# A change to a kernel

A Trainium2 kernel in raw Bass. Each change is traced through the code before it is run; then its result is given, and at the end why.

## The inputs

From the reference program:

~~~python
kernel_name = 'mk_gnn_ffn_d2_gnn_r8_a59c07'
~~~

The reference program's inputs, by name, type and shape:

~~~text
x: float32 [6250, 256]
src: int32 [206250]
dst: int32 [206250]
L0_gnn_W: float32 [256, 256]
L0_gnn_b: float32 [256]
L0_gnn_gamma: float32 [256]
L0_gnn_beta: float32 [256]
L0_ffn_router_w: float32 [8, 256]
L0_ffn_w1: float32 [8, 256, 256]
L0_ffn_b1: float32 [8, 256]
L0_ffn_w2: float32 [8, 256, 256]
L0_ffn_b2: float32 [8, 256]
L1_gnn_W: float32 [256, 256]
L1_gnn_a_src: float32 [4, 64]
L1_gnn_a_dst: float32 [4, 64]
L1_gnn_bias_gat: float32 [256]
L1_gnn_W_res: float32 [256, 256]
L1_gnn_b_res: float32 [256]
L1_gnn_gamma: float32 [256]
L1_gnn_beta: float32 [256]
L1_ffn_gate_w: float32 [256, 8]
L1_ffn_gate_b: float32 [8]
L1_ffn_w1: float32 [8, 256, 1024]
L1_ffn_b1: float32 [8, 1024]
L1_ffn_w2: float32 [8, 1024, 256]
L1_ffn_b2: float32 [8, 256]
~~~

## The kernel

This version passes the check below. Parts that the changes do not touch are left out, as marked.

~~~python
from contextlib import ExitStack
import concourse.bass as bass
from concourse import mybir
ALU = mybir.AluOpType
ACT = mybir.ActivationFunctionType
AX_X = mybir.AxisListType.X
F32 = mybir.dt.float32
BF16 = mybir.dt.bfloat16
I32 = mybir.dt.int32
U32 = mybir.dt.uint32
P = 128
NODES = 6250
D = 256
KC = D // P
NB = -(-NODES // P)
TAIL = NODES - (NB - 1) * P
EDGES = 206250
T = 2
GROUP = T * P
NG = -(-EDGES // GROUP)
NGP = NG + 1
HCH = 16
ECOLS = -(-EDGES // (P * HCH)) * HCH
PAD_DST = 8191
STEPS = NG + NB - 1
W = 16
SPW = W // T
NW = -(-STEPS // SPW)
STEPS4 = NW * SPW
SQ = -(-STEPS4 // P)
BANK = 512
H = 4
C = D // H
HW_ = C + 1
RW = H * HW_
RA = RW + H
WH = W * H
MASK = 3 * P + 2
LN_EPS = 1e-5
# ... lines 40 to 45 stand in the diff
    def __init__(self, eng, sem):
        self.eng, self.sem, self.base = eng, sem, 0
        self.i, self.per, self.k = 0, None, 0
    def begin(self, i=0, per=None):
        assert self.k == 0
        self.i, self.per, self.k = i, per, 0
    def link(self, ins):
        self.k += 1
        ins.then_inc(self.sem, 1)
        self.eng.wait_ge(self.sem, self.i * (self.per or 0) + (self.base + self.k))
    def link_after(self, ins, between):
        self.k += 1
        ins.then_inc(self.sem, 1)
        if between is not None:
            between()
        self.eng.wait_ge(self.sem, self.i * (self.per or 0) + (self.base + self.k))
    def note(self, ins):
# ... lines 63 to 71 left out
    def end(self, trips=1):
        assert self.per is None or self.k == self.per, (self.k, self.per)
        self.base += self.k * trips
        self.i, self.per, self.k = 0, None, 0
def at_least(eng, sem, n):
    if not isinstance(n, int) or n > 0:
        eng.wait_ge(sem, n)
def starts_of(nc, eng, g, first, count, n):
    row = g["rank_of_step"][0:1, n, bass.ds(first, count)]
    scale = (RA, 3 * H)[n]
    _, values = nc.values_load_multi_w_load_instructions(
        row, engines=[eng.engine], min_val=0, max_val=(NB - 1) * scale,
        skip_runtime_bounds_check_because="a rank of at most NB - 1, times the width of one")
    return values
def rows_of(nc, eng, g, i, count, n):
    _, values = nc.values_load_multi_w_load_instructions(
        g["block_of_rank"][0:1, n, bass.ds(i, count)], engines=[eng.engine], min_val=0, max_val=(NB - 1) * (P, D)[n],
        skip_runtime_bounds_check_because="a block number of at most NB - 1, times the width of one")
# ... lines 90 to 92 left out
def tile_at(t, i, width):
    return t[:, bass.ds(i * width, width)]
# ... lines 95 to 100 left out
def memory(nc, ctx, phase, spent=None):
    def sb(name, shape, dt=F32):
        return ctx.enter_context(nc.sbuf_tensor(f"{phase}_{name}", shape, dt))
    def ps(name, width):
        return ctx.enter_context(nc.psum_tensor(f"{phase}_{name}", [P, 512], F32))[:, 0:width]
    def sem(name):
        made = ctx.enter_context(nc.semaphore(f"{phase}_{name}"))
        if spent is not None:
            spent.append(made)
        return made
    return sb, ps, sem
def start_phase(nc, a, g):
    with ExitStack() as ctx:
        sb, ps, sem = memory(nc, ctx, "start", g["spent"])
# ... lines 115 to 118 left out
        assert SETS * SET == NB and EDGES % GROUP and 0 < LAST <= P
        iota_f = sb("iota_f", [P, SQ * P])
        pidx_i = sb("pidx_i", [P, 1], I32)
        pidx = sb("pidx", [P, 1])
        spos_i = sb("spos_i", [P, SQ], I32)
        spos = sb("spos", [P, SQ])
        nid_i = sb("nid_i", [P, NB], I32)
        nid = sb("nid", [P, NB])
        last_i = sb("last_i", [P, SQ], I32)
        digit_i = sb("digit_i", [P, 2, SQ], I32)
# ... lines 129 to 151 left out
        grp_i = sb("grp_i", [P, SQ], I32)
# ... lines 153 to 155 left out
        reach_i = sb("reach_i", [P, NB], I32)
# ... lines 157 to 161 left out
        dst_s = sb("dst_s", [P, SQ, GROUP + 1], I32)
        src_s = sb("src_s", [P, SQ, GROUP], I32)
        work = [sb(f"work{k}", [P, 3, GROUP]) for k in range(2)]
        masks = sb("masks", [P, SQ * T, MASK], BF16)
        drow = sb("drow", [P, SQ, GROUP], BF16)
        ends = sb("ends", [P, 2, SQ * T])
# ... lines 168 to 181 left out
        with ExitStack() as counted:
            deg_rows = [counted.enter_context(nc.sbuf_tensor(f"start_deg_rows{k}", [P, SET, GROUP + 1], I32)) for k in range(2)]
# ... lines 184 to 200 left out
        edge_ps = ps("edge_ps", T * P).rearrange("p (t e) -> p t e", t=T)
# ... lines 202 to 207 left out
        w_loaded = sem("w_loaded")
        x_in = [sem(f"x_in{k}") for k in range(SETS)]
        consts = sem("consts")
        hot_ready = sem("hot_ready")
        groups_counted = sem("groups_counted")
        groups_ready = sem("groups_ready")
        keys_ready = sem("keys_ready")
        keys_spread = sem("keys_spread")
        within_ready = sem("within_ready")
        blocks_counted = sem("blocks_counted")
        groups_known = sem("groups_known")
        blocks_known = sem("blocks_known")
        reach_known = sem("reach_known")
        edges_in, *deg_in = g["row_fetches"]
        deg_used = sem("deg_used")
        work_ready = sem("work_ready")
        edges_turned = sem("edges_turned")
# ... lines 225 to 230 stand in the diff
        w_ready = sem("w_ready")
        var_ready = sem("var_ready")
        root_ready = sem("root_ready")
        scales_ready = sem("scales_ready")
        xn_ready = sem("xn_ready")
        xn_turned = sem("xn_turned")
        xn_t_ready = sem("xn_t_ready")
        rows_ready = sem("rows_ready")
        rows_kept = sem("rows_kept")
        reach_ready = sem("reach_ready")
        degrees = sem("degrees")
        dinv_ready = sem("dinv_ready")
        high_ready = sem("high_ready")
        parts_ready = sem("parts_ready")
        rows_out = [sem(f"rows_out{k}") for k in range(DEEP)]
        block = ctx.enter_context(nc.Block())
        def cuts(n):
            return [slice(c, min(c + BANK, n)) for c in range(0, n, BANK)]
        @block.gpsimd
        def _(pool):
# ... lines 251 to 255 left out
            for q in range(SQ):
                for out, arr in ((dst_s[:, q, :], a["dst_rows"]), (src_s[:, q, :], a["src"])):
                    nc.gpsimd.indirect_dma_start(
                        out=out, out_offset=None, in_=arr[:, :],
                        in_offset=bass.IndirectOffsetOnAxis(ap=grp_i[:, q:q + 1], axis=0)).then_inc(edges_in, 16)
            pool.wait_ge(reach_known, 1)
            for b in range(NB):
                m, i = divmod(b, SET)
                if i == 0:
                    at_least(pool, deg_used, m - 1)
                nc.gpsimd.indirect_dma_start(
                    out=deg_rows[m % 2][:, i, :], out_offset=None, in_=a["dst_rows"][:, :],
                    in_offset=bass.IndirectOffsetOnAxis(ap=reach_i[:, b:b + 1], axis=0)).then_inc(deg_in[m % 2], 16)
        @block.sync
        def _(sp):
            sp.wait_ge(pads_ready, 1)
            with nc.allow_non_contiguous_dma(reason="the last destination of each group"):
                sp.dma_start(last_i[:, 0:SQ - 1], a["dst"][0:(SQ - 1) * P, GROUP - 1:GROUP].rearrange("(q p) one -> p (q one)", p=P)
                             ).then_inc(last_in, 16)
                sp.dma_start(last_i[0:LAST, SQ - 1:SQ], a["dst"][(SQ - 1) * P:NGP, GROUP - 1:GROUP]).then_inc(last_in, 16)
            sp.dma_start(w_in[:, :, :], a["L0_gnn_W"].rearrange("(o p) k -> p o k", p=P)).then_inc(w_loaded, 16)
            sp.wait_ge(blocks_known, 1)
# ... lines 278 to 283 stand in the diff
                sp.wait_ge(masks_ready, 1)
                sp.dma_start(g["masks"].rearrange("(q p t) c -> p q t c", p=P, t=T),
                             masks[:, :, :].rearrange("p (q t) c -> p q t c", t=T)).then_inc(masks_out, 16)
                sp.dma_start(g["drow"].rearrange("(q p) e -> p q e", p=P), drow[:, :, :]).then_inc(masks_out, 16)
                for n in range(2):
                    sp.dma_start(g["ends"][n, 1:1 + SQ * P * T].rearrange("(q p t) -> p q t", p=P, t=T),
                                 ends[:, n, :].rearrange("p (q t) -> p q t", t=T)).then_inc(masks_out, 16)
                sp.wait_ge(masks_out, 16 * 6)
                for n in range(2):
                    row = g["ends"][n, 0:NW * W].rearrange("(w t) -> w t", t=W)
                    sp.dma_start(span[:, n, 0:W], row).then_inc(span_in, 16)
                    tail = g["ends"][n, W:W + NW * W].rearrange("(w t) -> w t", t=W)
                    sp.dma_start(span[:, n, W:W + 2], tail[:, 0:2]).then_inc(span_in, 16)
            sp.wait_ge(flags_ready, 1)
            sp.dma_start(g["flags"][:, :], head_flags[:, :, :, :].rearrange("w n h t -> w (n h t)")).then_inc(masks_out, 16)
            for m in range(SETS):
                for i, at in enumerate(rows_of(nc, sp, g, m * SET, SET, 0), m * SET):
                    sp.wait_ge(parts_ready, i + 1)
                    sp.dma_start(g["table0"][bass.ds(at, P), :], parts[i % DEEP][:, :, :].rearrange("p s d -> p (s d)")
                                 ).then_inc(rows_out[i % DEEP], 16)
# ... lines 304 to 309 stand in the diff
            ch = Chain(dve, own)
            v.memset(last_i[:, SQ - 1:SQ], PAD_DST).then_inc(pads_ready, 1)
            v.memset(zero_row[:, :], 0.0)
            v.memset(masks[:, :, 0:1], NEG)
            v.memset(masks[:, :, P:P + 2], NEG)
            v.memset(g["ones"][:, :], 1.0)
            v.memset(ones_b[:, :], 1.0)
            v.memset(reach_next[:, :, :], 0.0)
            v.memset(g["eps"][:, :], LN_EPS).then_inc(consts, 1)
            dve.wait_ge(iotas, 4)
            ch.link(v.tensor_copy(pidx[:, :], pidx_i[:, :]))
            ch.link(v.tensor_copy(iota_f[:, :], iota_i))
            v.tensor_scalar(g["upper"][:, :], iota_f[:, 0:P], pidx[:, 0:1], None, ALU.is_ge).then_inc(consts, 1)
            dve.wait_ge(last_in, 32)
            v.tensor_scalar(digit_i[:, 0, :], last_i[:, :], P - 1, None, ALU.bitwise_and)
            ch.link(v.tensor_scalar(digit_i[:, 1, :], last_i[:, :], 7, None, ALU.logical_shift_right))
            ch.link(v.tensor_copy(digit[:, :, :], digit_i[:, :, :]))
# ... lines 327 to 369 left out
            for n, scale in enumerate((P, D)):
# ... lines 371 to 376 left out
            for k, c in enumerate(cuts(SQ * P)):
                for n, scale in enumerate((RA, 3 * H)):
# ... lines 379 to 400 left out
            def edge_work(q):
                at_least(dve, edges_turned, 3 * (q - 1))
                ds_, nx_ = dst_s[:, q, 0:GROUP], dst_s[:, q, 1:GROUP + 1]
                v.tensor_copy(work[q % 2][:, 0, :], src_s[:, q, :])
# ... lines 405 to 407 left out
            def tile_masks():
                for q in range(SQ):
                    d3 = dst_s[:, q, 0:GROUP].rearrange("p (t e) -> p t e", t=T)
                    m = masks[:, q * T:(q + 1) * T, :]
                    v.tensor_copy(ends[:, 0, q * T:(q + 1) * T], d3[:, :, 0])
                    v.tensor_copy(ends[:, 1, q * T:(q + 1) * T], d3[:, :, P - 1])
                    v.tensor_tensor(m[:, :, 1:P], d3[:, :, 1:P], d3[:, :, 0:P - 1], ALU.not_equal)
                    v.tensor_tensor(m[:, :, P + 2:2 * P + 2], d3, d3[:, :, 0:1].broadcast_to([P, T, P]), ALU.not_equal)
                    v.tensor_tensor(m[:, :, 2 * P + 2:3 * P + 2], d3, d3[:, :, P - 1:P].broadcast_to([P, T, P]), ALU.not_equal)
# ... lines 417 to 436 left out
            dve.wait_ge(edges_in, 32 * SQ)
# ... lines 438 to 476 left out
        def _(act):
# ... lines 478 to 482 left out
            def keep_edges(n):
                q, arr = divmod(n, 3)
                act.wait_ge(edges_turned, n + 1)
                out = g["edges"][arr][:, q * P * T:(q + 1) * P * T].rearrange("e (s t) -> e t s", t=T)
# ... lines 487 to 500 left out
            def scaled(i):
                at_least(act, rows_out[i % DEEP], 16 * (i // DEEP))
                rows = tile_at(g["acc"], i, RA)[:, 0:D]
                s.activation(parts[i % DEEP][:, 0, :], rows, ACT.Copy, scale=g["dinv"][:, i:i + 1])
                s.activation(rows, rows, ACT.Copy, scale=g["dinv"][:, i:i + 1]).then_inc(high_ready, 1)
# ... lines 506 to 510 left out
            for i in range(NB + 2):
                m, at = divmod(i, SET)
# ... lines 513 to 520 left out
                if at in EDGES_AT and m < SQ:
                    keep_edges(3 * m + EDGES_AT.index(at))
# ... lines 523 to 529 left out
        def _(pe):
# ... lines 531 to 555 left out
            for k, c in enumerate(cuts(SQ * P)):
# ... lines 557 to 564 left out
            def rows(i):
# ... lines 566 to 570 left out
            def turn_edges(n):
                q, arr = divmod(n, 3)
                pe.wait_ge(work_ready, q + 1)
                at_least(pe, edges_kept, n)
                for tt in range(T):
# ... lines 576 to 578 left out
            assert SQ == SETS
            for i in range(NB + 1):
                if i < NB:
                    turn(i)
                if i:
                    rows(i - 1)
                m, at = divmod(i, SET)
                if at in EDGES_AT and m < SQ:
                    turn_edges(3 * m + EDGES_AT.index(at))
# ... lines 588 to 595 left out
def emit_stats(nc, dve, ch, xf, pitch, stats, mean, var, half, var_ready):
    v = nc.vector
    with dve.Fori(0, NB) as i:
        v.bn_stats(stats[:, bass.ds(i * 6, 6)], xf[:, bass.ds(i * pitch, D)])
# ... lines 600 to 607 left out
def flow_phase(nc, a, g):
    with ExitStack() as ctx:
        sb, ps, sem = memory(nc, ctx, "flow")
        RING = 14
        AHEAD = 7
# ... lines 613 to 615 left out
        NA = RW + H
        LAPS = STEPS // LAP
        assert LAP % RING == 0 and LAP % (2 * AHEAD) == 0 and STARTS[2] * 2 == LAP
        assert all((LAP * q + at) * NB >= STEPS * (PER * q + c) for q in range(LAPS + 1) for c, at in enumerate(STARTS))
        assert LAPS * PER == NB - 1 and STEPS - LAPS * LAP <= STARTS[1]
        index = g["edges"][0]
        rows = [sb(f"rows{k}", [P, T, 3 * D], BF16) for k in range(RING)]
        onehot = [sb(f"onehot{k}", [P, AHEAD * T, P], BF16) for k in range(2)]
# ... lines 624 to 633 left out
        node = sb("node", [P, D])
# ... lines 635 to 664 left out
        row = [sb(f"row{k}", [P, RW]) for k in range(2)]
# ... lines 666 to 676 left out
        rows_in = [sem(f"rows_in{k}") for k in range(RING)]
        onehot_ready = sem("onehot_ready")
        summed = sem("summed")
# ... lines 680 to 723 left out
        def _(pool):
            for n in range(STEPS):
                at_least(pool, summed, n - RING + 1)
                for t in range(T):
                    nc.gpsimd.indirect_dma_start(
                        out=rows[n % RING][:, t, :], out_offset=None, in_=g["table0"][:, :],
                        in_offset=bass.IndirectOffsetOnAxis(ap=index[:, n * T + t:n * T + t + 1], axis=0)
                        ).then_inc(rows_in[n % RING], 16)
# ... lines 732 to 734 left out
        def _(sp):
            with nc.allow_non_contiguous_dma(reason="rows broadcast"):
# ... lines 737 to 754 left out
            def load(n, c):
# ... lines 756 to 759 left out
                sp.dma_start(x_blk[k][:, :], a["x"][bass.ds(at, P), :]).then_inc(x_loaded[k], 16)
            def store(b, c):
# ... lines 762 to 764 left out
                sp.dma_start(g["table1"][bass.ds(at, P), :], row[k % 2][:, :]).then_inc(rows_out[k % 2], 16)
                sp.wait_ge(res_ready, b + 1)
                sp.dma_start(g["x_mid"][bass.ds(at, P), :], x_blk[k][:, :]).then_inc(x_out[k % 2], 16)
                sp.dma_start(g["residual"][bass.ds(at, P), :], res[k % 2][:, :]).then_inc(rows_out[k % 2], 16)
            def lap(j):
                for c, _, _, n in quarters(j):
# ... lines 771 to 780 left out
        def _(dve):
            v = nc.vector
            ch = Chain(dve, own)
            def onehots(w, k):
                at_least(dve, summed, (w - 1) * AHEAD)
                dst = tile_at(g["edges"][1], w, AHEAD * T).unsqueeze(2).broadcast_to([P, AHEAD * T, P])
                v.tensor_tensor(onehot[k][:, :, :], iota_ps[:, :].unsqueeze(1).broadcast_to([P, AHEAD * T, P]), dst,
                                ALU.is_equal).then_inc(onehot_ready, 1)
            def add(step, i, at):
                into = g["acc"][:, bass.ds(at, D)]
                dve.wait_ge(summed, step + 1)
                at_least(dve, added, step)
                v.tensor_tensor(into, sum_ps[i % 2][:, :], into, ALU.add).then_inc(added, 1)
            def prepare_weights():
                dve.wait_ge(loaded, 16 * NLOAD)
                v.tensor_scalar(down[:, :], g["iota"][:, 0:E], -1.0, float(E), ALU.mult, ALU.add)
                heads = w_aug[:, :, 0:RW].rearrange("p c (h n) -> p c h n", n=HW_)
# ... lines 798 to 808 left out
                for c in range(KC):
                    ins = v.reduce_sum(w_aug[:, c, RW:NA], prod[:, c, :].rearrange("p (h n) -> p h n", h=H), AX_X)
# ... lines 811 to 818 left out
            def from_sums(n):
                ch.link(v.scalar_tensor_tensor(node[:, :], tile_at(g["acc"], n, RA)[:, 0:D], g["dinv"][:, bass.ds(n, 1)],
                                               bias[:, :], ALU.mult, ALU.add))
                norm_stats(0, node[:, :])
            def normed(n):
                rooted(0, n)
                ch.link(v.tensor_scalar(node[:, :], node[:, :], mv[:, 0, 0:1], rstd[:, 0:1], ALU.subtract, ALU.mult))
                ch.link(v.tensor_tensor(node[:, :], node[:, :], gamma[:, :], ALU.mult))
                ch.note(v.tensor_tensor(node[:, :], node[:, :], beta[:, :], ALU.add))
            def joined(n, k):
                ch.settle()
                dve.wait_ge(x_loaded[k], (n - k) * (16 // PER) + 16)
                ch.link(v.scalar_tensor_tensor(node[:, :], node[:, :], 0.0, x_blk[k][:, :], ALU.max, ALU.add))
                norm_stats(1, node[:, :])
            def token(n, k):
                rooted(1, n)
                v.tensor_scalar(xn[:, :], node[:, :], mv[:, 1, 0:1], rstd[:, 1:2], ALU.subtract, ALU.mult).then_inc(xn_ready, 1)
                dve.wait_ge(xn_ready, n + 1)
                ch.link(v.tensor_tensor(x_blk[k][:, :], node[:, :], xn[:, :], ALU.add))
# ... lines 838 to 885 left out
            def piece(s, n, c):
# ... lines 887 to 915 left out
                if s in (9, 11, 13, 14, 16) and x:
                    add_y(n - 1, kx, (9, 11, 13, 14, 16).index(s) + 3)
            def lap(j):
# ... lines 919 to 921 left out
                for c, at, length, n in quarters(j):
                    for s in range(length):
                        i = at + s
                        step = j * LAP + i
                        if whole or step < STEPS:
                            if i % AHEAD == 0:
                                starts = starts_of(nc, dve, g, step, AHEAD, 0)
                                if whole or step + AHEAD < STEPS:
                                    onehots(j * (LAP // AHEAD) + (i // AHEAD + 1), (i // AHEAD + 1) % 2)
                            add(step, i, starts[i % AHEAD])
# ... lines 932 to 944 left out
            part = [g["dst_parts"][:, :].rearrange("p (b n h) -> p b n h", n=3, h=H)[:, :, n, :] for n in range(3)]
            ch.link(v.tensor_copy(part[0], dst))
            ch.link(v.tensor_tensor(left[:, :, :], dst, part[0], ALU.subtract))
            ch.link(v.tensor_copy(part[1], left[:, :, :]))
            v.tensor_tensor(part[2], left[:, :, :], part[1], ALU.subtract)
        @block.scalar
        def _(act):
# ... lines 952 to 980 left out
            def table_row(n, k):
# ... lines 982 to 984 left out
                heads = y_ps[0][:, 0:RW].rearrange("p (h n) -> p h n", n=HW_)
                st = tile_at(g["state"], n, 2 * H)
                s.copy(st[:, 0:H], y_ps[0][:, RW:NA])
                s.copy(st[:, H:2 * H].unsqueeze(2), heads[:, :, C:HW_])
                s.copy(row[k % 2][:, :], y_ps[0][:, 0:RW]).then_inc(rows_ready, 1)
            def lap(j):
                for c, _, _, n in quarters(j):
# ... lines 992 to 1024 left out
        def _(pe):
            t = nc.tensor
            def sums(j, i):
                step = j * LAP + i
                pe.wait_ge(rows_in[i % RING], j * (LAP // RING * 16 * T) + (i // RING + 1) * (16 * T))
                if i % AHEAD == 0:
                    pe.wait_ge(onehot_ready, j * (LAP // AHEAD) + (i // AHEAD + 1))
                at_least(pe, added, step - 1)
                for u in range(T):
                    for part in range(3):
                        ins = t.matmul(sum_ps[i % 2][:, :], onehot[i // AHEAD % 2][:, i % AHEAD * T + u, :],
                                       rows[i % RING][:, u, part * D:(part + 1) * D],
                                       start=(u == 0 and part == 0), stop=(u == T - 1 and part == 2))
                ins.then_inc(summed, 1)
# ... lines 1039 to 1117 left out
            def lap(j):
                for c, at, length, n in quarters(j):
                    for s in range(length):
                        if not isinstance(j, int) or j * LAP + at + s < STEPS:
# ... lines 1122 to 1124 left out
                        if isinstance(j, int) and j == 0 and c == 2 and s == 0:
                            pe.wait_ge(aug_ready, 1)
                        piece(s, n, c)
            laps(pe, lap)
def gat_steps_phase(nc, a, g):
    with ExitStack() as ctx:
        sb, ps, sem = memory(nc, ctx, "gat_steps")
        RING = 4
        BANKS = 3
        TICKS = 3
        STAGES = 9
        Q = 4
        QT = W // Q
        index = g["edges"][0]
        rows = [sb(f"rows{k}", [P, W, RA]) for k in range(RING)]
        onehot = [sb(f"onehot{k}", [P, W, P]) for k in range(2)]
        onehot_t = sb("onehot_t", [P, W * P], BF16)
# ... lines 1142 to 1147 stand in the diff
        with_left = sb("with_left", [WH, P])
        seg_max = sb("seg_max", [WH, P])
        left_in = sb("left_in", [1, H, W])
        right_in = sb("right_in", [1, H, W])
        carry = sb("carry", [1, 2, H, W])
        open_max = [sb(f"open_max{k}", [1, H]) for k in range(2)]
        dst_parts = [sb(f"dst_parts{k}", [P, SPW, 3 * H], BF16) for k in range(2)]
        dst_term = sb("dst_term", [P, W, H])
        z1 = sb("z1", [P, W, H])
        z2 = sb("z2", [P, W, H])
        z3 = sb("z3", [P, W, H])
        z4 = sb("z4", [P, W, H])
        arg = [sb(f"arg{k}", [P, W, H]) for k in range(2)]
        open_in = sb("open_in", [1, H])
        f1 = sb("f1", [1, H])
        f2 = sb("f2", [1, H])
        f3 = sb("f3", [1, H])
# ... lines 1165 to 1172 left out
        self_row = sb("self_row", [P, RW])
# ... lines 1174 to 1177 left out
        node = sb("node", [P, D])
# ... lines 1179 to 1183 left out
        offset = sb("offset", [P, 2])
        xn_t = sb("xn_t", [P, KC, P])
        gamma = sb("gamma", [P, D])
        gate = sb("gate", [P, KC, E])
        gate_b = sb("gate_b", [P, E])
        front_ps = ps("front_ps", D + E)
        xt_ps = front_ps[:, 0:D].rearrange("p (c n) -> p c n", c=KC)
        logit_ps = front_ps[:, D:D + E]
        lanes_ps = ps("lanes_ps", P + 2 * WH + 2)
        turn_ps, ends_ps = lanes_ps[:, 0:P], lanes_ps[:, P:P + 2 * WH + 2]
        terms_ps = ps("terms_ps", W * 3 * H + WH + H)
        dst_ps = terms_ps[:, 0:W * 3 * H].rearrange("p (t n h) -> p t n h", n=3, h=H)
        back_ps = terms_ps[:, W * 3 * H:W * 3 * H + WH].rearrange("p (h t) -> p t h", h=H)
        fade_ps = terms_ps[:, W * 3 * H + WH:W * 3 * H + WH + H]
        weight_ps = ps("weight_ps", WH).rearrange("p (t h) -> p t h", h=H)
        iota_ps = ps("iota_ps", P + 1)
        sum_ps = [ps(f"sum_ps{k}", RA) for k in range(BANKS)]
# ... lines 1201 to 1206 stand in the diff
        scores_turned = sem("scores_turned")
        dst_picked = sem("dst_picked")
        dst_ready = sem("dst_ready")
        scanned = sem("scanned")
        ends_ready = sem("ends_ready")
        chained = sem("chained")
        carry_ready = sem("carry_ready")
        max_ready = sem("max_ready")
        back_ready = sem("back_ready")
        arg_ready = sem("arg_ready")
        weights_ready = sem("weights_ready")
        weighed = sem("weighed")
        act_weighed = sem("act_weighed")
        fade_arg_ready = sem("fade_arg_ready")
        fade_spread = sem("fade_spread")
        fade_ready = sem("fade_ready")
        summed = sem("summed")
# ... lines 1224 to 1234 left out
        normed = [sem(f"normed{n}") for n in range(2)]
        xn_turned = sem("xn_turned")
        xn_t_ready = sem("xn_t_ready")
        logits_ready = sem("logits_ready")
        logits_kept = sem("logits_kept")
        block = ctx.enter_context(nc.Block())
        def headed_one(ap):
            return ap.rearrange("p (h n) -> p h n", n=HW_)
        def headed(ap):
            return ap.rearrange("p t (h n) -> p t h n", n=HW_)
        def scores_of(k):
            return headed(rows[k][:, :, 0:RW])[:, :, :, C]
        def done_by(k):
            return -(-STEPS * (k + 1) // NB)
        def begins(k):
            return (done_by(k) - 1) // SPW * TICKS + TICKS - 1
        def due(tick):
# ... lines 1252 to 1263 stand in the diff
        @block.sync
        def _(sp):
            def load(w, k):
                at_least(sp, max_ready, w - 1)
                for h in range(H):
                    sp.dma_start(mask[k][h * W:(h + 1) * W, :], g["masks"][bass.ds(w * W, W), :]).then_inc(flags_in[k], 16)
                sp.dma_start(flags[k][:, :, :, :].rearrange("one n h t -> one (n h t)"), g["flags"][bass.ds(w, 1), :]
                             ).then_inc(flags_in[k], 16)
                at_least(sp, onehot_t_ready, w - 1)
                sp.dma_start(drow[k][:, :], g["drow"].rearrange("s e -> (s e)")[bass.ds(w * (W * P), W * P)].partition_broadcast(P)
                             ).then_inc(flags_in[k], 16)
            def fetch(k):
                at = row_of(nc, sp, g, k)
                at_least(sp, var_ready[1], k)
                for into, arr in ((self_row, "table1"), (res, "residual"), (x_mid, "x_mid")):
                    sp.dma_start(into[:, :], g[arr][bass.ds(at, P), :]).then_inc(fetched, 16)
            def store(k):
                at = row_of(nc, sp, g, k)
# ... lines 1282 to 1297 stand in the diff
                        if k + 1 < NB:
                            fetch(k + 1)
            for k in range(NB):
                if begins(k) + 6 >= (NW - 2) * TICKS:
                    store(k)
                    if k + 1 < NB:
                        fetch(k + 1)
            sp.wait_ge(stored, 32 * NB)
        @block.vector
        def _(dve):
            v = nc.vector
            ch = Chain(dve, own)
            def spread_dst(w, k, trip):
                dve.wait_ge(flags_in[k], trip * (16 * (H + 2)))
                at_least(dve, dst_ready, w)
                v.tensor_tensor(onehot_t[:, :], drow[k][:, :], iota_ps[:, P:P + 1].broadcast_to([P, W * P]), ALU.is_equal
                                ).then_inc(onehot_t_ready, 1)
# ... lines 1315 to 1346 left out
            def onehots(w, k):
                at_least(dve, summed, (w - 1) * SPW)
# ... lines 1349 to 1351 left out
            def edges(w, k, r):
# ... lines 1353 to 1357 left out
                v.tensor_tensor(rows[r][:, :, RW:RA], back_ps[:, :, :], last, ALU.mult)
# ... lines 1359 to 1374 left out
            def weigh(w, r, q):
                dve.wait_ge(weights_ready, w + 1)
                tiles = slice(q * QT, (q + 1) * QT)
                msg = headed(rows[r][:, tiles, 0:RW])[:, :, :, 0:C]
                v.tensor_tensor(msg, msg, weight_ps[:, tiles, :].unsqueeze(3).broadcast_to([P, QT, H, C]),
                                ALU.mult).then_inc(weighed, 1)
            def fold(w, k, at):
                into = g["acc"][:, bass.ds(at, RW)].rearrange("p (h n) -> p h n", n=HW_)
                dve.wait_ge(fade_ready, w + 1)
                at_least(dve, added, w * SPW)
                ch.link(v.tensor_tensor(into, into, fade[k][:, :].unsqueeze(2).broadcast_to([P, H, HW_]), ALU.mult))
            def add(w, s, at):
                into = g["acc"][:, bass.ds(at, RA)]
                dve.wait_ge(summed, w * SPW + s + 1)
                at_least(dve, added, w * SPW + s)
                v.tensor_tensor(into, sum_ps[(w * SPW + s) % BANKS][:, :], into, ALU.add).then_inc(added, 1)
            acc = g["acc"][:, :].rearrange("p (b w) -> p b w", w=RA)
            state = g["state"][:, :].rearrange("p (b two h) -> p b two h", two=2, h=H)
            def maxima(k):
                at_least(dve, added, done_by(k))
                ch.link(v.tensor_tensor(far[0][:, :], acc[:, k, RW:RA], state[:, k, 0, :], ALU.add))
# ... lines 1396 to 1399 left out
            def shares(k):
                dve.wait_ge(share_exp, k + 1)
                ch.link(v.tensor_tensor(den[:, :], headed_one(acc[:, k, 0:RW])[:, :, C], share[:, 0, :], ALU.mult))
# ... lines 1403 to 1410 left out
            def blend(k):
                dve.wait_ge(shared, k + 1)
                ch.link(v.tensor_tensor(node[:, :], others[:, :], mine[:, :], ALU.add))
                ch.link(v.tensor_tensor(node[:, :], node[:, :], res[:, :], ALU.add))
                norm_stats(0, node[:, :])
# ... lines 1416 to 1420 left out
            def join(k):
                dve.wait_ge(normed[0], k + 1)
                at_least(dve, stored, 32 * k)
                ch.link(v.tensor_tensor(node[:, :], node[:, :], gamma[:, :], ALU.mult))
                ch.link(v.tensor_tensor(x_new[:, :], node[:, :], x_mid[:, :], ALU.add))
# ... lines 1426 to 1445 left out
            def slot(w, more=True):
                n, k, r = w + 1, (w + 1) % 2, (w + 1) % RING
                u, rw = w, w % RING
                at = starts_of(nc, dve, g, w * SPW, SPW, 0)
                def adds(q):
                    for s in range(q * SPW // Q, (q + 1) * SPW // Q):
# ... lines 1452 to 1475 left out
            v.memset(right_in[:, :, :], NEG)
            dve.drain()
            spread_dst(0, 0, 1)
            scan(0, 0)
            chain(0, 0)
            segments(0, 0)
            onehots(0, 0)
            edges(0, 0, 0)
            ch.note(v.tensor_scalar(absent[:, :], g["dinv"][:, :], 0.9, -1.0e30, ALU.is_ge, ALU.mult))
            ch.link(v.tensor_tensor(own_e[0][:, :, :], state[:, :, 1, :], state[:, :, 0, :], ALU.add))
            ch.link(v.scalar_tensor_tensor(own_e[1][:, :, :], own_e[0][:, :, :], 0.2, own_e[0][:, :, :], ALU.mult, ALU.max))
            dve.wait_ge(gates_in, 48)
            for w in range(NW):
                slot(w, w < NW - 1)
            for at in range(NW * TICKS, LAST_TICK):
                tick(at)
        @block.scalar
        def _(act):
            s = nc.scalar
            def scores(w, k, r, trips):
                act.wait_ge(rows_in[r], trips * (16 * W))
                at_least(act, arg_ready, w - 1)
                s.copy(score[k][:, :, :].rearrange("p h t -> p t h"), scores_of(r)).then_inc(scores_ready, 1)
            def pick_dst(w, k):
                at = starts_of(nc, act, g, w * SPW, SPW, 1)
                at_least(act, dst_ready, w - 1)
                for s_ in range(SPW):
                    ins = s.copy(dst_parts[k][:, s_, :], g["dst_parts"][:, bass.ds(at[s_], 3 * H)])
                ins.then_inc(dst_picked, 1)
            def exps(w, k, r):
                act.wait_ge(arg_ready, w + 1)
                at_least(act, weighed, w * (Q // 2))
                s.activation(weight_ps[:, :, :], arg[k][:, :, :], ACT.Exp)
                s.activation(scores_of(r), arg[k][:, :, :], ACT.Exp).then_inc(weights_ready, 1)
            def weigh(w, r, q):
                act.wait_ge(weights_ready, w + 1)
                for t in range(q * QT, (q + 1) * QT):
                    for h in range(H):
                        msg = headed(rows[r][:, :, 0:RW])[:, t, h, :]
                        ins = s.activation(msg[:, 0:C], msg[:, 0:C], ACT.Copy, scale=msg[:, C:C + 1])
                ins.then_inc(act_weighed, 1)
# ... lines 1517 to 1519 left out
            def share_out(k):
                act.wait_ge(share_scaled, k + 1)
                act.wait_ge(fetched, 48 * (k + 1))
                acc = headed_one(tile_at(g["acc"], k, RA)[:, 0:RW])
# ... lines 1524 to 1531 left out
            def norm(n, k):
                act.wait_ge(scale_ready[n], k + 1)
                src, out = ((node[:, :], node[:, :]), (x_new[:, :], tile_at(g["acc"], k, RA)[:, 0:D]))[n]
# ... lines 1535 to 1553 left out
            def slot(w, more):
                n, k, r = w + 1, (w + 1) % 2, (w + 1) % RING
                if more:
                    scores(n, k, r, n // RING + 1)
                weigh(w, w % RING, 1)
                weigh(w, w % RING, 3)
# ... lines 1560 to 1577 left out
        def _(pe):
# ... lines 1579 to 1584 left out
            def dst_terms(w, k):
# ... lines 1586 to 1589 left out
                for i in range(W):
                    ins = t.matmul(dst_ps[:, i, :, :].rearrange("p n h -> p (n h)"), onehot_t[:, i * P:(i + 1) * P],
                                   dst_parts[k][:, i // T, :], start=True, stop=True)
# ... lines 1593 to 1617 left out
            def sums(w, k, r, s):
                at_least(pe, added, w * SPW + s - (BANKS - 1))
                for i in range(s * T, (s + 1) * T):
# ... lines 1621 to 1624 left out
                    ins = t.matmul(sum_ps[(w * SPW + s) % BANKS][:, :], onehot[k][:, i, :], rows[r][:, i, :],
                                   start=(i == s * T), stop=(i == s * T + T - 1))
                ins.then_inc(summed, 1)
# ... lines 1628 to 1644 left out
            def slot(w, more):
                n, k = w + 1, (w + 1) % 2
                kw, rw = w % 2, w % RING
                def quarter(q):
                    for s in range(q * SPW // Q, (q + 1) * SPW // Q):
# ... lines 1650 to 1678 left out
def expert_phase(nc, a, g, out):
    with ExitStack() as ctx:
        sb, ps, sem = memory(nc, ctx, "expert")
# ... lines 1682 to 1687 left out
        assert PITCH == NT * P and NB % CHUNK == 0 and (RA * NB) >= NB * (P + 2 * CELLS)
# ... lines 1689 to 1697 left out
        before = sb("before", [P, NB, E])
# ... lines 1699 to 1701 left out
        place = sb("place", [P, NB])
        kept = sb("kept", [P, NB])
        home = sb("home", [P, NB])
        index = sb("index", [P, NB], I32)
        cell_i = sb("cell_i", [P, 2, NB], I32)
# ... lines 1707 to 1711 left out
        fetch_id = sb("fetch_id", [P, CELLS], I32)
        empty = sb("empty", [P, CELLS])
        out_id = sb("out_id", [P, CELLS], I32)
# ... lines 1715 to 1724 left out
        flag = [sb(f"flag{n}", [P, D], I32) for n in range(3)]
# ... lines 1726 to 1747 left out
        rows_in = [[sem(f"rows_in{k}_{q}") for q in range(2)] for k in range(2)]
# ... lines 1749 to 1765 left out
        def _(sp):
# ... lines 1767 to 1780 left out
        def _(pool):
            def fetch(e):
                k = e % 2
                at_least(pool, y_ready, (e - 1) * NT)
                for t in range(NT):
                    nc.gpsimd.indirect_dma_start(
                        out=xe[k][:, t, :], out_offset=None, in_=g["ends_x"][:, :],
                        in_offset=bass.IndirectOffsetOnAxis(ap=fetch_id[:, e * NT + t:e * NT + t + 1], axis=0)
                        ).then_inc(rows_in[k][t // (NT // 2)], 16)
# ... lines 1790 to 1794 left out
            for e in range(E):
                for t in range(NT):
                    pool.wait_ge(y_ready, e * NT + t + 1)
                    nc.gpsimd.indirect_dma_start(
                        out=out[:, :], in_=y[t % R][:, :], in_offset=None,
                        out_offset=bass.IndirectOffsetOnAxis(ap=out_id[:, e * NT + t:e * NT + t + 1], axis=0),
# ... lines 1801 to 1806 left out
        def _(dve):
# ... lines 1808 to 1831 left out
            def placing():
# ... lines 1833 to 1842 left out
                ch.link(v.reduce_sum(place[:, :], before[:, :, :], AX_X))
                ch.link(v.scalar_tensor_tensor(kept[:, :], place[:, :], float(CAP), valid[:, :], ALU.is_le, ALU.mult))
                ch.note(v.scalar_tensor_tensor(place[:, :], place[:, :], -1.0, home[:, :], ALU.add, ALU.add))
                ch.link(v.tensor_scalar(kept[:, :], kept[:, :], -float(E * PITCH + P), float(E * PITCH + P), ALU.mult, ALU.add))
                ch.link(v.tensor_tensor(place[:, :], place[:, :], kept[:, :], ALU.add))
                ch.link(v.tensor_scalar(index[:, :], place[:, :], 0.0, None, ALU.max))
                ch.note(v.tensor_scalar(cell_i[:, 0, :], index[:, :], P - 1, None, ALU.bitwise_and))
                ch.link(v.tensor_scalar(cell_i[:, 1, :], index[:, :], 7, None, ALU.logical_shift_right))
# ... lines 1851 to 1900 left out
        def _(act):
# ... lines 1902 to 1907 left out
            def rows(e, n):
                q, c = divmod(n, KC)
# ... lines 1910 to 1913 left out
            def relu(e, u):
                half, f = divmod(u, FC)
# ... lines 1916 to 1920 left out
            for e in range(E):
                for n in range(KC):
                    rows(e, n)
                if e:
                    for n in range(KC, NX):
                        rows(e, n)
                for u in range(FC):
                    relu(e, u)
                if e == 0:
                    for n in range(KC, NX):
                        rows(e, n)
# ... lines 1932 to 1934 left out
        def _(pe):
# ... lines 1936 to 1953 left out
            def turn(e, q):
                k = e % 2
                pe.wait_ge(rows_in[k][q], (e // 2 + 1) * (16 * NT // 2))
# ... lines 1957 to 1982 left out
                    up(e, 0)
                up(e, 1)
                pe.wait_ge(hid_ready, e * NU + NU)
                for n in range(NT):
                    at_least(pe, y_read, e * NT + n - 1)
                    for f in range(FC):
                        ins = t.matmul(y_ps[n % 2][0:held(n), :], hid[:, f, n * P:n * P + held(n)], w2[e % 2][:, f, :],
                                       start=(f == 0), stop=(f == FC - 1))
                    ins.then_inc(down_ready, 1)
def program(nc, a, out):
    with ExitStack() as whole:
        def sb(name, shape, dt=F32, ctx=whole):
            return ctx.enter_context(nc.sbuf_tensor(name, shape, dt))
        g = {"table0": nc.dram_tensor("table0", [NB * P, 3 * D], BF16).ap(),
             "table1": nc.dram_tensor("table1", [NB * P, RW], F32).ap(),
             "residual": nc.dram_tensor("residual", [NB * P, D], F32).ap(),
             "x_mid": nc.dram_tensor("x_mid", [NB * P, D], F32).ap(),
# ... lines 2000 to 2005 stand in the diff
             "ident": sb("ident", [P, P]),
             "upper": sb("upper", [P, P]), "ones": sb("ones", [P, P]), "eps": sb("eps", [P, 1]),
             "spent": [],
             "row_fetches": [whole.enter_context(nc.semaphore(name)) for name in ("edges_in", "deg_in0", "deg_in1")], }
        def x_tile(name, ctx):
            g["x"] = ctx.enter_context(nc.sbuf_tensor(name, [P, NB, D], F32, side="right"))
            g["xf"] = g["x"][:, :, :].rearrange("p b d -> p (b d)")
        with ExitStack() as graph:
            g["edges"] = [sb(f"edges{n}", [P, SQ * P * T], dt, graph) for n, dt in enumerate((I32, F32, BF16))]
            g["rank_of_step"] = sb("rank_of_step", [1, 2, SQ * P], I32, graph)
            g["block_of_rank"] = sb("block_of_rank", [1, 2, NB], I32, graph)
            g["name"] = sb("name", [P, NB], F32, graph)
            g["later"] = sb("later", [NB, NB], F32, graph)
            g["dinv"] = sb("dinv", [P, NB], F32, graph)
            g["state"] = sb("state", [P, NB * 2 * H], F32, graph)
            g["dst_parts"] = sb("dst_parts", [P, NB * 3 * H], BF16, graph)
            with ExitStack() as first_x:
# ... lines 2023 to 2035 left out
def kernel(**inputs):
# ... lines 2037 to 2041 left out
    for name in INS:
# ... lines 2043 to 2045 left out
        if name in ("src", "dst"):
            if name == "dst":
                flat = _np.concatenate([v, _np.full(P * ECOLS - EDGES, PAD_DST, v.dtype)]).reshape(P, ECOLS)
                arrays["in_dst_flat"] = flat
                aps["dst_flat"] = nc.dram_tensor("in_dst_flat", flat.shape, mybir.dt.from_np(flat.dtype), kind="ExternalInput").ap()
            pad = _np.full(NGP * GROUP - EDGES, PAD_DST if name == "dst" else 0, v.dtype)
            v = _np.concatenate([v, pad]).reshape(NGP, GROUP)
        if name == "dst":
            rows = _np.concatenate([v, _np.append(v[1:, 0], v.dtype.type(PAD_DST))[:, None]], axis=1)
            arrays["in_dst_rows"] = _np.ascontiguousarray(rows)
            aps["dst_rows"] = nc.dram_tensor("in_dst_rows", rows.shape, mybir.dt.from_np(rows.dtype), kind="ExternalInput").ap()
# ... lines 2057 to 2059 left out
        aps[name] = nc.dram_tensor(f"in_{name}", v.shape, mybir.dt.from_np(v.dtype), kind="ExternalInput").ap()
    out = nc.dram_tensor("out_0", (NODES, D), F32, kind="ExternalOutput").ap()
# ... lines 2062 to 2064 left out
~~~

## The check

Each version is built for the chip and then run in the instruction-level simulator with its race detector on. The run must end, and the outputs must be finite and agree with the reference within bounds. A version can fail by a data race, a semaphore race, a deadlock, NaN or inf, wrong values, a read of memory that it has not written, or a refusal by the build. The simulator fills memory that was never written with NaN and refuses most reads of bytes that still belong to an earlier tile.

## Change 1, to the kernel above

~~~diff
--- before.py
+++ after.py
@@ -40,6 +40,7 @@
 E = 8
 NEG = -1.0e38
 F = 1024
+SINGLE_AT, SINGLES = (20, 62, 104), [q * P + p for q in range(SQ) for p in (20, 62, 104) if q * P + p < STEPS - 1]
 CAP = -(-5 * NODES // (4 * E))
 PITCH = -(-CAP // P) * P
 class Chain:
@@ -225,6 +226,7 @@
         edges_kept = sem("edges_kept")
         masks_ready = sem("masks_ready")
         masks_out = sem("masks_out")
+        singles_out = sem("singles_out")
         span_in = sem("span_in")
         flags_ready = sem("flags_ready")
         w_turned = sem("w_turned")
@@ -278,6 +280,10 @@
             for m in range(SETS):
                 for i, at in enumerate(rows_of(nc, sp, g, m * SET, SET, 0)):
                     sp.dma_start(g["x"][:, m * SET + i, :], a["x"][bass.ds(at, P), :]).then_inc(x_in[m], 16)
+            sp.wait_ge(edges_in, 32 * SQ)
+            pitch = SINGLE_AT[1] - SINGLE_AT[0]
+            assert all(p == SINGLE_AT[0] + i * pitch for i, p in enumerate(SINGLE_AT))
+            sp.dma_start(g["single_src"][:, :, :], src_s[SINGLE_AT[0]:SINGLE_AT[-1] + 1:pitch, :, P:2 * P]).then_inc(singles_out, 16)
             with nc.allow_non_contiguous_dma(reason="the ends of each tile"):
                 for n in range(2):
                     sp.dma_start(g["ends"][n:n + 1, 0:1], zero_row[:, 0:1]).then_inc(masks_out, 16)
@@ -304,6 +310,7 @@
             for k in range(DEEP):
                 sp.wait_ge(rows_out[k], 16 * len(range(k, NB, DEEP)))
             sp.wait_ge(masks_out, 16 * 7)
+            sp.wait_ge(singles_out, 16)
         @block.vector
         def _(dve):
             v = nc.vector
@@ -1142,6 +1149,8 @@
         drow = [sb(f"drow{k}", [P, W * P], BF16) for k in range(2)]
         mask = [sb(f"mask{k}", [WH, MASK], BF16) for k in range(2)]
         flags = [sb(f"flags{k}", [1, 4, H, W]) for k in range(2)]
+        single = [sb(f"single{k}", [P, RW]) for k in range(2)]
+        single_at = [sb(f"single_at{k}", [1, P], I32) for k in range(2)]
         score = [sb(f"score{k}", [P, H, W]) for k in range(2)]
         pre_max = sb("pre_max", [WH, P])
         run_max = sb("run_max", [WH, P])
@@ -1201,6 +1210,8 @@
         own = sem("own")
         rows_in = [sem(f"rows_in{k}") for k in range(RING)]
         flags_in = [sem(f"flags_in{k}") for k in range(2)]
+        single_at_in = [sem(f"single_at_in{k}") for k in range(2)]
+        single_in = [sem(f"single_in{k}") for k in range(4)]
         onehot_t_ready = sem("onehot_t_ready")
         onehot_ready = sem("onehot_ready")
         scores_ready = sem("scores_ready")
@@ -1252,12 +1263,18 @@
             return [(k, tick - begins(k)) for k in range(NB) if 0 <= tick - begins(k) < STAGES]
         assert all(begins(k + 1) - begins(k) >= 6 for k in range(NB - 1))
         LAST_TICK = begins(NB - 1) + STAGES
+        by_sync = [s * T + T - 1 for s in SINGLES]
+        AHEAD, BATCH = 7, 8
+        PART = -(-P // (BATCH * (AHEAD - 2))) * BATCH
+        assert all(b - a >= (AHEAD - 2) * W for a, b in zip(by_sync, by_sync[1:])) and by_sync[0] >= 2 * W
         @block.gpsimd
         def _(pool):
             for n in range(NW * W):
                 w, t = divmod(n, W)
                 if w >= RING and t % T == 0:
                     pool.wait_ge(summed, n // T - RING * SPW + 1)
+                if n in by_sync:
+                    continue
                 nc.gpsimd.indirect_dma_start(
                     out=rows[w % RING][:, t, 0:RW], out_offset=None, in_=g["table1"][:, :],
                     in_offset=bass.IndirectOffsetOnAxis(ap=index[:, n:n + 1], axis=0)).then_inc(rows_in[w % RING], 16)
@@ -1282,16 +1299,53 @@
                 sp.wait_ge(normed[1], k + 1)
                 sp.dma_start(g["ends_x"][bass.ds(at, P), 0:D], x_new[:, :]).then_inc(stored, 16)
                 sp.dma_start(g["ends_x"][bass.ds(at, P), D:2 * D], tile_at(g["acc"], k, RA)[:, 0:D]).then_inc(stored, 16)
+            def number(j):
+                q, p = divmod(by_sync[j] // T, P)
+                if j >= 2:
+                    sp.wait_ge(single_in[(j - 2) % 4], 16 * P * ((j - 2) // 4 + 1))
+                sp.dma_start(single_at[j % 2][:, :], g["single_src"][SINGLE_AT.index(p), q:q + 1, :]).then_inc(single_at_in[j % 2], 16)
+            def lines(j, part):
+                if part == 0:
+                    sp.wait_ge(single_at_in[j % 2], 16 * (j // 2 + 1))
+                    if j >= 2:
+                        w = by_sync[j - 2] // W
+                        sp.wait_ge(rows_in[w % RING], (w // RING + 1) * 16 * W)
+                for at in range(part * PART, min((part + 1) * PART, P), BATCH):
+                    _, numbers = nc.values_load_multi_w_load_instructions(
+                        single_at[j % 2][0:1, at:at + BATCH], engines=[sp.engine], min_val=0, max_val=NB * P - 1,
+                        skip_runtime_bounds_check_because="a node's number")
+                    for p, number_ in enumerate(numbers, at):
+                        sp.dma_start(single[j % 2][p:p + 1, :], g["table1"][bass.ds(number_, 1), :]).then_inc(single_in[j % 4], 16)
+            def place(j):
+                w, t = divmod(by_sync[j], W)
+                sp.wait_ge(single_in[j % 4], 16 * P * (j // 4 + 1))
+                at_least(sp, summed, (w - RING) * SPW + (t // T) + 1)
+                sp.dma_start(rows[w % RING][:, t, 0:RW], single[j % 2][:, :]).then_inc(rows_in[w % RING], 16)
+            def singles(w):
+                for j, n in enumerate(by_sync):
+                    if n // W == w + 1:
+                        place(j)
+                        if j + 2 < len(by_sync):
+                            number(j + 2)
+                for j, n in enumerate(by_sync):
+                    part = w - (n // W + 1 - AHEAD) if j else w
+                    if 0 <= part < AHEAD - 2:
+                        lines(j, part)
             with nc.allow_non_contiguous_dma(reason="the gate's 8 columns"):
                 for t, src in ((gamma[:, :], a["L1_gnn_gamma"].partition_broadcast(P)),
                                (gate[:, :, :], a["L1_ffn_gate_w"].rearrange("(c p) e -> p c e", p=P)),
                                (gate_b[:, :], a["L1_ffn_gate_b"].partition_broadcast(P))):
                     sp.dma_start(t, src).then_inc(gates_in, 16)
+            number(0)
+            number(1)
             fetch(0)
             load(0, 0)
+            singles(0)
             load(1, 1)
+            singles(1)
             for w in range(2, NW):
                 load(w, w % 2)
+                singles(w)
                 for k in range(NB):
                     if begins(k) + 6 == (w - 2) * TICKS + begins(k) % TICKS:
                         store(k)
@@ -2000,6 +2054,7 @@
              "masks": nc.dram_tensor("masks", [SQ * P * T, MASK], BF16).ap(),
              "drow": nc.dram_tensor("drow", [SQ * P, GROUP], BF16).ap(),
              "ends": nc.dram_tensor("ends", [2, 1 + SQ * P * T], F32).ap(),
+             "single_src": nc.dram_tensor("single_src", [len(SINGLE_AT), SQ, P], I32).ap(),
              "flags": nc.dram_tensor("flags", [NW, 4 * H * W], F32).ap(),
              "ends_x": nc.dram_tensor("ends_x", [NB * P, 2 * D], F32).ap(),
              "iota": sb("iota", [P, P]), "pidx": sb("pidx", [P, 1]),
~~~

### Trace

1. The diff, hunk by hunk.
   - Constants: `SINGLE_AT`, `SINGLES`.
   - Start phase: semaphore `singles_out`. SP waits `edges_in`, then stores three partitions of `src_s` to DRAM `single_src`. The phase's end waits `singles_out`.
   - gat_steps memory: `single` (2 × [P, RW] F32), `single_at` (2 × [1, P] I32), semaphores `single_at_in` (2) and `single_in` (4).
   - `by_sync`, `AHEAD`, `BATCH`, `PART` and an assert. Pool skips the tiles in `by_sync`.
   - SP gains `number`, `lines`, `place`, `singles`, and calls to them around `load`.
   - DRAM tensor `single_src` [3, SQ, P] I32.

2. Constants by hand. NB = 49, NG = ceil(206250/256) = 806, STEPS = 806 + 48 = 854, SPW = 8, NW = 107, STEPS4 = 856, SQ = 7. `SINGLES` keeps q*128 + p < 853: three for each q from 0 to 5, then 788 and 830, with 872 dropped. That gives 20 entries: 20, 62, 104, 148, and so on. `by_sync = s * T + T - 1` gives 41, 125, 209, 297, ..., 1661. The gaps are 84, 84 and 88, against the required (7 - 2)*16 = 80. `by_sync[0]` is 41 >= 32. The assert holds.

3. Start-phase store. Does `src_s` hold its bytes when SP reads it? Pool's indirect DMAs issue 2 per q, each +16, so the total is 32*7 = 224, and `sp.wait_ge(edges_in, 32 * SQ)` asks for exactly 224. The source slice 20:105:42 picks partitions 20, 62 and 104 through dim 0. Its later dims stay inside the row: q, then 128 contiguous int32. The Trainium skill's DMA page objects to non-leading dims that step partitions, which this is not. The shapes are [3, 7, 128] on both sides. Partition p, slot q is step q*128 + p, and columns P:2P are tile 1, which matches the odd `by_sync` tile. SP has already waited `blocks_known` before this point, and the printed Pool lines issue the edge gathers before `reach_known`, so no printed line makes the gathers depend on a later SP instruction. What precedes them in lines 251 to 255 is left out. The end wait of 16 on `singles_out` covers the one store, so `single_src` is written before gat_steps reads it.

4. New buffers. Per partition they take 2*260*4 + 2*128*4 = 3104 bytes. The gat_steps total cannot be formed from the printed lines. `single_src` adds no SBUF.

5. Pool's skip and `rows_in`. Window 2 covers n = 32..47. Pool now issues 15 DMAs (240) and SP must supply the 16th for n = 41. ScalarE waits `trips * (16 * W)` = 256. Could Pool's window 6 supply the missing 16? At n = 96 Pool waits summed >= 48 - 32 + 1 = 17, which is the first step of window 2. ScalarE's scores for that window need `rows_in[2]` full. Pool's own summed wait is at even t, and `by_sync` tiles have odd t, so `continue` skips no wait. Nothing but SP's `place(0)` completes window 2.

6. `number`. `number(0)` and `number(1)` fill the two `single_at` buffers, +16 each on separate semaphores. For j >= 2 the wait on `single_in[(j - 2) % 4]` covers the row fetches that used the old numbers. The call sits after `place(j)`, which waits for the same count. A later overwrite of the numbers is therefore ordered.

7. `lines` sizes. `PART = -(-P // (BATCH * (AHEAD - 2))) * BATCH`: -128 // 40 = -4, so PART = 4*8 = 32. Parts 0 to 3 issue 32 one-row DMAs each, and part 4 is range(128, 128), empty. One whole single takes four calls and yields 128*16 = 2048 on `single_in[j % 4]`.

8. Schedule for a middle single, j = 1. n = 125, n // W = 7. `part = w - (7 + 1 - 7)` = w - 1, so parts 0 to 4 run at w = 1..5. `place(1)` runs when n // W == w + 1, at w = 6. All 128 rows are issued by w = 4, so this one is in time. The last, j = 19, has n = 1661 and n // W = 103: parts at w = 97..101, place at w = 102. Also in time.

9. Schedule for j = 0. Is the special case `if j else w` early enough? The expression parses as (w - (...)) if j else w, so part = w. n = 41, n // W = 2.
   - `singles(0)`: the place loop needs n // W == 1, and none matches. The second loop gives j = 0 part 0, so `lines(0, 0)` issues rows 0..31. `single_in[0]` can reach 32*16 = 512. For j = 1 the part is -1, so nothing runs.
   - `singles(1)`: the place loop runs first. n // W == 2 matches j = 0, so `place(0)` runs before `lines(0, 1)`.
   - `place(0)` does `sp.wait_ge(single_in[j % 4], 16 * P * (j // 4 + 1))`, which is `single_in[0]` >= 2048.

   Parts 1 to 3 of single 0 would be issued at w = 1, 2 and 3, all behind this wait on the same SP stream.

10. Can anything else raise `single_in[0]`? Only `lines` increments it, for j = 0, 4, 8, ..., and only SP runs `lines`. `singles(0)` is called once before `singles(1)`, and neither `number` nor `load` touches it. The semaphore stops at 512 and SP waits for ever. The dependency holds on any timing, since the missing 96 DMAs are later instructions of the engine that waits for them.

11. Consequences. Single 0 is never placed, `rows_in[2]` stays at 240 and window 2 is never scored. SP never reaches `load(2, 0)` either. All engines eventually stop behind it.

12. Remaining places. `place` for w = 7 waits summed >= 3*8 + 6 + 1 = 31, and Pool's formula at n = 124 gives 62 - 32 + 1 = 31, so the slot's reuse agrees. In `lines(j, 0)` the wait on `rows_in` with (w // RING + 1)*256 covers the earlier placement out of `single[j % 2]`. Before the hang, `lines(0, 0)` waits `single_at_in[0]` >= 16 and then reads `table1`, written in the flow phase. Each of its 32 DMAs writes its own partition of `single[0]`. No two of them overlap.

13. Weighing. The start-phase store and the ring hand-over close on their counts. The certain fault is single 0: four parts are needed, one is issued, and `place(0)` asks for 2048 where 512 is the most that can arrive. The assert `by_sync[0] >= 2 * W` admits this case. The forecast is that the run stops in a deadlock in gat_steps with SP at `single_in[0]`. A build refusal for space, or over something in unprinted lines, is the smaller alternative.

Verdict before the run: it deadlocks (chance of passing: 3 in 100).

### Result

The version deadlocked.

~~~text
DeadlockException: Deadlock detected!
simulate(): machine quiescent with 5 timeline(s) still parked — deadlock:
  Core 0: SP waits for an instruction of its own.
  The program has branches, so an instruction said to be still to come may never run.
  Core 0: SP is stuck at I-21555 (DMACopy, kernel.py:1323): gat_steps_single_in0 (Sem220) is 512 and must be >= 2048. SP I-21579 (DMACopy, kernel.py:1318) would add 16, but comes 4 instructions after this wait, on the same engine; 607 more instructions would add to it.
  Core 0: PL is stuck at I-15639 (RegisterMove, just before kernel.py:1278): gat_steps_summed (Sem243) is 8 and must be >= 9. PE I-69599 (Matmult, kernel.py:1679) would add 1, but comes 25 instructions after I-69570, where PE is stuck; 847 more instructions would add to it.
  Core 0: ACT is stuck at I-57814 (EventSemaphore, just before kernel.py:1552): gat_steps_rows_in2 (Sem214) is 240 and must be >= 256. SP I-21555 (DMACopy, kernel.py:1323) would add 16, but SP is stuck at it; 416 more instructions would add to it.
  Core 0: DVE is stuck at I-42142 (EventSemaphore, just before kernel.py:1367): gat_steps_flags_in0 (Sem216) is 96 and must be >= 192. SP I-22016 (DMACopy, kernel.py:1286) would add 16, but comes 138 instructions after I-21555, where SP is stuck; 317 more instructions would add to it.
  ... the rest is left out
~~~

## Trying a fix

Steps 9 and 10 found it: the message's 512 is the part issued by `singles(0)`, and its 2048 is what `place(0)` asks in `singles(1)`. The repair must issue all parts of single 0 at `w` 0; later singles already finish theirs before `place`.

~~~diff
--- before.py
+++ after.py
@@ -1329,7 +1329,7 @@
                             number(j + 2)
                 for j, n in enumerate(by_sync):
-                    part = w - (n // W + 1 - AHEAD) if j else w
-                    if 0 <= part < AHEAD - 2:
-                        lines(j, part)
+                    for part in range(AHEAD - 2):
+                        if w == (n // W + 1 - AHEAD + part if j else 0):
+                            lines(j, part)
             with nc.allow_non_contiguous_dma(reason="the gate's 8 columns"):
                 for t, src in ((gamma[:, :], a["L1_gnn_gamma"].partition_broadcast(P)),
~~~

`singles(0)` now issues 128 row DMAs for single 0, so `single_in[0]` reaches 2048 from instructions ahead of `place(0)`. Their only wait is `single_at_in[0]`, which `number(0)` supplies. Later singles keep their schedule, and no buffer or semaphore is added. The risks are more row DMAs in flight at once and a fault in later singles that the deadlock hid. The printed counts close for those, so passing is likely. Chance of passing: 83 in 100.

The patched version stopped with an error in the simulator.

~~~text
RuntimeError: Attempt to update semaphore #214 gat_steps_rows_in2 but it's being used by a software dma
~~~

### A second try, on top of the first

The first fault is gone: SP passes the wait for single 0, and the run meets a second fault that the deadlock hid. Pool's indirect gathers, software DMAs, increment `rows_in[w % RING]`, and the change makes `place` increment the same semaphore from SP. `place(0)`, for `n` 41 in window 2, names `rows_in[2]`, which is `gat_steps_rows_in2` in the message. SP's increment needs a semaphore that no software DMA uses. `single_in[j % 4]` has only SP increments, so `place` can add its 16 there: each single then gives 16 * 129 = 2064. ScalarE must count the placed tiles out of `rows_in` and wait for `single_in`. The waits in `number` and `lines` take the new count. A new semaphore would work too, but would spend another number.

~~~diff
--- before.py
+++ after.py
@@ -1303,5 +1303,5 @@
                 q, p = divmod(by_sync[j] // T, P)
                 if j >= 2:
-                    sp.wait_ge(single_in[(j - 2) % 4], 16 * P * ((j - 2) // 4 + 1))
+                    sp.wait_ge(single_in[(j - 2) % 4], 16 * (P + 1) * ((j - 2) // 4 + 1))
                 sp.dma_start(single_at[j % 2][:, :], g["single_src"][SINGLE_AT.index(p), q:q + 1, :]).then_inc(single_at_in[j % 2], 16)
             def lines(j, part):
@@ -1309,6 +1309,5 @@
                     sp.wait_ge(single_at_in[j % 2], 16 * (j // 2 + 1))
                     if j >= 2:
-                        w = by_sync[j - 2] // W
-                        sp.wait_ge(rows_in[w % RING], (w // RING + 1) * 16 * W)
+                        sp.wait_ge(single_in[(j - 2) % 4], 16 * (P + 1) * ((j - 2) // 4 + 1))
                 for at in range(part * PART, min((part + 1) * PART, P), BATCH):
                     _, numbers = nc.values_load_multi_w_load_instructions(
@@ -1319,7 +1318,7 @@
             def place(j):
                 w, t = divmod(by_sync[j], W)
-                sp.wait_ge(single_in[j % 4], 16 * P * (j // 4 + 1))
+                sp.wait_ge(single_in[j % 4], 16 * (P + 1) * (j // 4) + 16 * P)
                 at_least(sp, summed, (w - RING) * SPW + (t // T) + 1)
-                sp.dma_start(rows[w % RING][:, t, 0:RW], single[j % 2][:, :]).then_inc(rows_in[w % RING], 16)
+                sp.dma_start(rows[w % RING][:, t, 0:RW], single[j % 2][:, :]).then_inc(single_in[j % 4], 16)
             def singles(w):
                 for j, n in enumerate(by_sync):
@@ -1548,5 +1547,8 @@
             s = nc.scalar
             def scores(w, k, r, trips):
-                act.wait_ge(rows_in[r], trips * (16 * W))
+                act.wait_ge(rows_in[r], trips * (16 * W) - 16 * sum(n // W in range(r, w + 1, RING) for n in by_sync))
+                for j, n in enumerate(by_sync):
+                    if n // W == w:
+                        act.wait_ge(single_in[j % 4], 16 * (P + 1) * (j // 4 + 1))
                 at_least(act, arg_ready, w - 1)
                 s.copy(score[k][:, :, :].rearrange("p h t -> p t h"), scores_of(r)).then_inc(scores_ready, 1)
~~~

`rows_in` is now raised by Pool alone, and window 2 asks ScalarE for 240 there and 2064 on `single_in[0]`. The next use of a `single_in` comes four singles later, after a `summed` wait that follows ScalarE's wait, so no increment races. The largest count is 5 * 2064 = 10320. The main risk is a left-out line that also waits for 256 on `rows_in`; likely none does, since ScalarE's `scores` gates the window. A pass is likely. Chance of passing: 80 in 100.

The patched version passed the check.

The pass confirms both cures together; no run tested each second-try hunk alone, and the patched version was not run on a chip. Left-out lines were a guess: none blocked on `rows_in` at 256. The patch gives up spreading single 0's fetches over windows. `number(j + 2)`, right after `place(j)`, now also waits for that copy to land; 2048 of that single's 2064 would suffice there. The first try's "must issue all parts of single 0 at `w` 0" is too strict: parts issued at `w` 1 ahead of `place(0)` would meet its wait too.

## Why change 1 failed

The code decides the first fault: an in-order engine waits for increments that its own later instructions make. A chip would hang too, which the Trainium skill's hang page describes as an unsatisfiable set of semaphore waits (not run). Before the change, the one printed wait of SP here for increments of its own DMAs, `stored` at `32 * NB`, came after it had issued all of them.

The second fault has another rule, which the simulator enforces: it refuses an update by SP's DMA to a semaphore that a software DMA is using. The run does not show what a chip would do there. A DMA issued from GpSimd is a software one, by the Trainium skill's DMA page; one issued from SP is not. So a right total is not enough: the sources that make it up must be allowed to share the semaphore. Before the change, the printed increments of each ring slot's semaphore all came from Pool's gathers.

The trace in hindsight. The forecast of the first run was right. Step 9 decided it, and step 10 fixed the most that can arrive. The message agrees: 607 more adders plus the one named make 608, which is 5·128 less the 32 issued. It also bears out step 5's count and the missing `load(2, 0)` of step 11, since `flags_in0` is 96 against 192.

Steps 5 and 13 missed the second fault. Step 5 let SP supply the 16th increment of window 2, and step 13 let the ring hand-over close on its counts; neither asked whether SP may raise a semaphore of Pool's software DMAs. The second run refused it. Step 12's `rows_in` wait in `lines` was never tested: both failing runs stop before j = 2 reaches it, and the patched version replaces it. Step 3 rested in part on left-out lines; the run reached gat_steps, so that phase did not block.

To carry over. When a transfer is split into parts issued over several loop trips of one engine, run the first item by hand and check that every part is issued before that same engine waits for their full count. A special case for item 0 and the assert on its earliest position need their own numbers. When a transfer moves to another engine, check also who may raise its semaphore: a closing count does not show that.
